# Start-up and tail rework of a hand-synchronised post-LN attention + LoRA kernel: split query-weight load, later LoRA/FFN loads, weight split on the Scalar engine, fewer early score chunks, last LayerNorm on the Vector engine

A Trainium2 kernel in raw Bass, reviewed for correctness before it was run.

## The reference

~~~python
import numpy as np
import jax
import jax.numpy as jnp
def _softmax(x, axis=-1):
    return jax.nn.softmax(x, axis=axis)
def _gelu(x):
    return jax.nn.gelu(x, approximate=True)
def _silu(x):
    return jax.nn.silu(x)
def _sigmoid(x):
    return jax.nn.sigmoid(x)
def _layernorm(x, axis=-1, eps=1e-05):
    m = jnp.mean(x, axis=axis, keepdims=True)
    v = jnp.var(x, axis=axis, keepdims=True)
    return (x - m) / jnp.sqrt(v + eps)
def _scatter_add(tgt, idx, src, axis=0):
    return tgt.at[idx].add(src)
def _segment_sum(src, seg, n):
    return jax.ops.segment_sum(src, seg, n)
kernel_name = 'mk_seq_postln_d1_jaxref_r8_7c0e26'
def setup_inputs(seed: int=0):
    np.random.seed(seed)
    _w = jnp.asarray
    def _L0_attn_setup():
        import jax, jax.numpy as jnp
        import numpy as np
        B, T, D = (1, 256, 512)
        H, G = (32, 8)
        HD = D // H
        REP = H // G
        KV_DIM = 2 * HD * G
        key = jax.random.key(seed)
        k0, k1, k2, k3 = jax.random.split(key, 4)
        x = jax.random.normal(k0, (B, T, D), dtype=jnp.float32)
        Wq = jax.random.normal(k1, (D, D), dtype=jnp.float32) * 0.02
        Wkv = jax.random.normal(k2, (D, KV_DIM), dtype=jnp.float32) * 0.02
        Wo = jax.random.normal(k3, (D, D), dtype=jnp.float32) * 0.02
        bo = jnp.zeros((D,), dtype=jnp.float32)
        return {'x': x, 'Wq': Wq, 'Wkv': Wkv, 'Wo': Wo, 'bo': bo}
    _L0_attn_in = _L0_attn_setup()
    def _L0_ffn_setup():
        import jax, jax.numpy as jnp
        import numpy as np
        B_, S, D_IN, D_OUT = (4, 256, 512, 512)
        N, RANK, ALPHA = (8, 16, 32)
        SCALE = ALPHA / RANK
        key = jax.random.key(seed)
        kx, ka, kb, kw, kbias = jax.random.split(key, 5)
        x = jax.random.normal(kx, (B_, S, D_IN), dtype=jnp.float32)
        lora_A = jax.random.normal(ka, (N, RANK, D_IN), dtype=jnp.float32) * (1.0 / np.sqrt(D_IN))
        lora_B = jax.random.normal(kb, (N, D_OUT, RANK), dtype=jnp.float32) * (1.0 / np.sqrt(RANK))
        W = jax.random.normal(kw, (D_OUT, D_IN), dtype=jnp.float32) * (1.0 / np.sqrt(D_IN))
        bias = jax.random.normal(kbias, (D_OUT,), dtype=jnp.float32) * 0.01
        lora_weights = jnp.full((N,), 1.0 / N, dtype=jnp.float32)
        return {'x': x, 'lora_A': lora_A, 'lora_B': lora_B, 'W': W, 'bias': bias, 'lora_weights': lora_weights}
    _L0_ffn_in = _L0_ffn_setup()
    _d = {'L0_attn_x': _L0_attn_in['x'], 'L0_attn_Wq': _L0_attn_in['Wq'], 'L0_attn_Wkv': _L0_attn_in['Wkv'], 'L0_attn_Wo': _L0_attn_in['Wo'], 'L0_attn_bo': _L0_attn_in['bo'], 'L0_ffn_lora_A': _L0_ffn_in['lora_A'], 'L0_ffn_lora_B': _L0_ffn_in['lora_B'], 'L0_ffn_W': _L0_ffn_in['W'], 'L0_ffn_bias': _L0_ffn_in['bias'], 'L0_ffn_lora_weights': _L0_ffn_in['lora_weights']}
    _x0 = _d['L0_attn_x']
    _d['L0_attn_x'] = jax.random.normal(jax.random.fold_in(jax.random.key(seed), 1), (1, 1024, 512), dtype=_x0.dtype)
    del _x0
    return _d
def reference(L0_attn_x, L0_attn_Wq, L0_attn_Wkv, L0_attn_Wo, L0_attn_bo, L0_ffn_lora_A, L0_ffn_lora_B, L0_ffn_W, L0_ffn_bias, L0_ffn_lora_weights):
    def _L0_attn_ref(x, Wq, Wkv, Wo, bo):
        import jax, jax.numpy as jnp
        import numpy as np
        B, T, D = (1, 256, 512)
        H, G = (32, 8)
        HD = D // H
        REP = H // G
        KV_DIM = 2 * HD * G
        b, t, d = x.shape
        q = jnp.dot(x, Wq).reshape(b, t, H, HD).transpose(0, 2, 1, 3)
        kv = jnp.dot(x, Wkv).reshape(b, t, G, 2, HD).transpose(2, 3, 0, 1, 4)
        k, v = (kv[:, 0], kv[:, 1])
        k = jnp.broadcast_to(k[:, :, None], (G, b, REP, t, HD)).reshape(b, H, t, HD)
        v = jnp.broadcast_to(v[:, :, None], (G, b, REP, t, HD)).reshape(b, H, t, HD)
        scores = jnp.einsum('bhqd,bhkd->bhqk', q, k)
        causal = jnp.triu(jnp.ones((t, t), dtype=bool), 1)
        scores = jnp.where(causal[None, None], -jnp.inf, scores)
        weights = jax.nn.softmax(scores * (1.0 / HD ** 0.5), axis=-1)
        ctx = jnp.einsum('bhqk,bhkd->bhqd', weights, v)
        ctx = ctx.transpose(0, 2, 1, 3).reshape(b, t, d)
        return jnp.dot(ctx, Wo) + bo
    def _L0_ffn_ref(x, lora_A, lora_B, W, bias, lora_weights):
        import jax, jax.numpy as jnp
        import numpy as np
        B_, S, D_IN, D_OUT = (4, 256, 512, 512)
        N, RANK, ALPHA = (8, 16, 32)
        SCALE = ALPHA / RANK
        h = jnp.einsum('bsd,nrd->nbsr', x, lora_A)
        coef = (SCALE * lora_weights)[:, None, None]
        lora_out = jnp.einsum('nbsr,nor->bso', h, lora_B * coef)
        base = jnp.einsum('bsd,od->bso', x, W) + bias
        return base + lora_out
    x = L0_attn_x
    x = _layernorm(x + _L0_attn_ref(x, L0_attn_Wq, L0_attn_Wkv, L0_attn_Wo, L0_attn_bo), axis=-1)
    x = _layernorm(x + _L0_ffn_ref(x, L0_ffn_lora_A, L0_ffn_lora_B, L0_ffn_W, L0_ffn_bias, L0_ffn_lora_weights), axis=-1)
    return x
_drawn_inputs = setup_inputs
def setup_inputs(seed=0):
    import zlib
    import numpy as np
    out = dict(_drawn_inputs(seed))
    spreads = {'L0_attn_bo': (0.0, 0.1), 'L0_ffn_lora_weights': (0.125, 0.2)}
    factors = {'L0_attn_Wq': 8.0, 'L0_attn_Wkv': 3.362, 'L0_attn_Wo': 3.759, 'L0_ffn_bias': 8.0}
    for name, (base, spread) in spreads.items():
        noise = np.random.default_rng([zlib.crc32(name.encode()), seed]).standard_normal(out[name].shape)
        drawn = base * np.exp(spread * noise) if base else spread * noise
        out[name] = jnp.asarray(drawn.astype(out[name].dtype))
    for name, factor in factors.items():
        out[name] = (out[name] * factor).astype(out[name].dtype)
    return out
~~~

## The kernel before

This version passed the check below.

Parts that the change does not touch are left out, as marked.

~~~python
import numpy as np
import concourse.bass as bass
from concourse import mybir
from contextlib import ExitStack
F32 = mybir.dt.float32
F32R = mybir.dt.float32r
BF16 = mybir.dt.bfloat16
ACT = mybir.ActivationFunctionType
ALU = mybir.AluOpType
AX = mybir.AxisListType.X
P = 128
LOWEST = -3.0e38
EPS = 1e-5
ONE_ONE = float(np.array([0x3F803F80], np.uint32).view(np.float32)[0])
ALPHA = 32
def postln_kernel(nc, x, wq, wkv, wo, bo, lora_a, lora_b, w, bias, lora_w, out):
    _, T, D = x.shape
    N_LORA, RANK, _ = lora_a.shape
    HD = 16
    H = D // HD
    G = wkv.shape[1] // (2 * HD)
    REP = H // G
    NC = D // P
    NT = T // P
    HT = T // 2
    TB = HT // P
    KD = G * HD
    HC = P // HD
    SCALE = 1.0 / HD ** 0.5
    LORA_SCALE = ALPHA / RANK
    assert KD == P and N_LORA * RANK == P and D == HT == 512 and REP == 4 and NC == TB == 4
    NPART = 3
    ROWS = 6 * HD
    NROW = ROWS + NPART
    NU = 2 * G
    CYCLES = [(u, kb) for u in range(NU) for kb in range(TB * (1 + u // G))]
    FIRST = [CYCLES.index((u, 0)) for u in range(NU)]
    NCYC = len(CYCLES)
    LEAD = 3
    SLOTS = 5
    NP_BUF = 3
# ... lines 42 to 48 left out
    CHUNKS = []
# ... lines 50 to 54 left out
    UNIT_CHUNKS = [sum(1 for ch in CHUNKS if ch[0] < u) for u in range(NU + 1)]
# ... lines 56 to 60 left out
    COST = [0]
# ... lines 62 to 65 left out
    ROWS_AT = {rows_cycle(u): u for u in range(1, NU)}
# ... lines 67 to 69 left out
    SCORE_BANKS = [0]
    for c in range(NCYC):
        SCORE_BANKS.append(SCORE_BANKS[-1] + len(heads_in_banks(score_width(c))))
    PLAN_A = [(("xT", 0, c), 0) for c in range(NC)]
    PLAN_A += [(("K", 0, 0), 0), (("Q", 0, 0), 0), (("V", 0, 0), 0), (("Q", 0, 1), 0), (("VT", 0, 0), 0)]
    PLAN_A += [(("xT", 1, c), 0) for c in range(NC)]
    PLAN_A += [(("Q", 0, 2), 5), (("K", 1, 0), 11), (("V", 1, 0), 15), (("Q", 0, 3), 20), (("VT", 1, 0), 22)]
    JOBS = [job for job, _ in PLAN_A]
    NJOB_A = len(JOBS)
    ROWS0_AFTER = 15
    LATER = [("Q", 1, c) for c in range(NC)] + [("bT", 0, 0)] + [("WE", 0, c) for c in range(NC)]
    JOBS += LATER
    JOB = {job: n for n, job in enumerate(JOBS)}
    RING = 4
    BLOCK_CYCLES = 2 * 2 * TB
    BY_ACT = ("V", "VT")
    PROJ = [j for j in JOBS if j[0] in ("K", "Q")]
    PROJ_A = sum(1 for j in JOBS[:NJOB_A] if j in PROJ)
# ... lines 88 to 93 left out
    DVE_KINDS = ("xT", "K", "Q", "bT", "WE")
    HIGH_KINDS = ("xT", "K", "Q", "WE")
    STEPS = [(kind, b, 0) for b in range(TB) for kind in ("T1a", "T1b", "T2", "WO", "T3", "FF")]
    FILL = dict(zip((3, 7, 11, 15, 18, 19, 23, 27, 30), LATER))
# ... lines 98 to 101 left out
    EARLY = [("T1a", TB + i, 0) for i in range(TB)]
    FILL.update(zip((86, 88, 91, 92), EARLY))
    FILL = dict(sorted(FILL.items()))
    assert len(FILL) == len(LATER + STEPS + EARLY) and max(FILL) < NCYC - 2 and not set(FILL) & set(ROWS_AT)
    assert list(FILL) == sorted(FILL)
    POOL_AT = {c + 1: [("low", PROJ.index(job))] for c, job in FILL.items() if job in PROJ}
    for b in range(TB):
        POOL_AT.setdefault(4 * b + 9, []).append(("x", b))
        POOL_AT.setdefault(4 * b + 19, []).append(("wo", b))
        POOL_AT.setdefault(FIRST[G] + b, []).append(("x", TB + b))
        c = [c for c, job in FILL.items() if job == ("WO", b, 0)][0] + 2
        while (c - FIRST[G]) % (2 * TB) not in (0, 1, 2):
            c += 1
        POOL_AT.setdefault(c, []).append(("bias", b))
    WO_HIGH_AT = [4 * c + 17 for c in range(NC)]
    PE_FILL = {"T1a": 520, "T1b": 520, "T2": 520, "T3": 520, "bT": 520, "WE": 1700}
    DVE_FILL = {"T1a": 700, "T1b": 700, "T2": 600, "T3": 600, "bT": 600, "WE": 600, "Q": 950, "WO": 1850, "FF": 1850}
    def pe_time(c):
        kind = FILL[c][0] if c in FILL else None
        return REP * score_width(c) * (1 + 1.1) / 2.4 + (PE_FILL.get(kind, 2600) if kind else 0)
    def dve_time(c):
        return DVE_FILL[FILL[c - 1][0]] if c - 1 in FILL else 0
    def level(chunks, cycles):
        total = COST[chunks[-1] + 1] - COST[chunks[0]]
        low, high = 0.0, 9.0
        for _ in range(40):
            ratio = (low + high) / 2
            room = [max(0.0, 1000 * ratio - 0.5 * dve_time(c) + 0.2 * pe_time(c)) for c in cycles]
            low, high = (low, ratio) if sum(room) > total else (ratio, high)
        done, due = 0.0, []
        for r in room:
            done += r
            due.append(sum(1 for n in chunks if COST[n + 1] - COST[chunks[0]] <= done + 1))
        due[-1] = len(chunks)
        return [chunks[0] + d for d in due]
    START_UNITS = 2
    TURN = FIRST[G] - LEAD
    DUE = [UNIT_CHUNKS[START_UNITS]]
    DUE += level(range(UNIT_CHUNKS[START_UNITS], UNIT_CHUNKS[G + 1]), range(TURN))
    for u in range(G + 1, NU):
        DUE += level(range(UNIT_CHUNKS[u], UNIT_CHUNKS[u + 1]), range(FIRST[u - 1] - LEAD, FIRST[u] - LEAD))
    DUE += [len(CHUNKS)] * (NCYC + 1 - len(DUE))
    for u in range(1, NU):
        for c in range(rows_cycle(u), NCYC):
            DUE[c] = max(DUE[c], UNIT_CHUNKS[u + 1])
    def chunks_of_cycle(c):
        lot = range(DUE[c], DUE[c + 1])
        return [lot[len(lot) * q // 4:len(lot) * (q + 1) // 4] for q in range(4)]
    MAX_BANKS, ST_BANKS = 3, 3
    PV_BANK, MISC = 6, 7
# ... lines 152 to 184 left out
    LONG = ("Q", "WO", "FF")
    CHUNK_BANK, CHUNK_BEHIND, MISC_BANK, MISC_BEHIND = place_banks()
    B0 = TB
    TURNED = [job for c, job in FILL.items() if job[0] in ("T1a", "T1b")]
    TURNED = [(b, int(kind == "T1b")) for kind, b, _ in TURNED] + [(TB + i, 1) for i in range(TB)]
    def turned(b, k):
        return TURNED.index((b, k)) + 1
    TAIL = [("T1b", 0), ("T1b", 1), ("T2", 0), ("T1b", 2), ("T2", 1), ("WO", 0), ("T1b", 3), ("T2", 2), ("WO", 1),
            ("T2", 3), ("WO", 2), ("T3", 0), ("WO", 3), ("T3", 1), ("FF", 0), ("T3", 2), ("FF", 1), ("T3", 3),
            ("FF", 2), ("FF", 3)]
    TAIL_ACT = [("T2", 0), ("T2", 1), ("T2", 2), ("N1", 0), ("T2", 3), ("N1", 1), ("T3", 0), ("N1", 2), ("T3", 1),
                ("N1", 3), ("T3", 2), ("N2", 0), ("T3", 3), ("N2", 1), ("N2", 2), ("N2", 3)]
    TAIL_POOL = [("root", 0), ("bias", 0), ("root", 1), ("bias", 1), ("root", 2), ("root", 3), ("root", 0),
                 ("bias", 2), ("root", 1), ("bias", 3), ("root", 2), ("root", 3)]
    def tail_bank(kind, i):
        return {"T1b": i, "T2": 4 + i % 2, "T3": 4 + i % 2, "WO": 6 + i % 2, "FF": i}[kind]
    ctx = ExitStack()
    with ctx:
        def sb(name, shape, dt=F32):
            return ctx.enter_context(nc.sbuf_tensor(name, shape, dt))
        def sem(name):
            return ctx.enter_context(nc.semaphore(name))
        WIDE = SCORE_BANKS[rows_cycle(NU - 1) + 1]
        X = sb("X", [P, NT, D])
        RAW = sb("RAW", [P, NU, HT])
# ... lines 210 to 212 left out
        XT = sb("XT", [P, 2, NC, T], F32R)
        WE = XT[:, 0, :, 0:D]
        WEL = XT[:, 1, :, 0:D]
        CT = XT[:, :, :, D:D + 2 * P].rearrange("p a c (b t) -> p b a c t", b=2)
        X1T = XT[:, :, :, D + 2 * P:D + 4 * P].rearrange("p a c (b t) -> p b a c t", b=2)
        WQ = sb("WQ", [P, 2, NC, D + 2 * KD], F32R)
        QS = sb("QS", [P, SLOTS, REP, HT], BF16)
        KS = sb("KS", [P, G, T], BF16)
        VX = sb("VX", [P, NT, G, 2 * HD])
        PB = sb("PB", [P, NP_BUF, REP, HT])
# ... lines 223 to 227 left out
        Z = sb("Z", [P, HT], BF16)
        scrap = sb("scrap", [P, 2, HT], BF16)
        coef = sb("coef", [P, N_LORA])
        MX = sb("MX", [P, 2, TB, REP, 2])
        NM = sb("NM", [P, 2, TB, REP])
        NM2 = sb("NM2", [P, 2, TB, REP])
        NMP = sb("NMP", [P, 2, TB, NPART, REP], BF16)
        NMR = sb("NMR", [P, 2, HT], BF16)
# ... lines 236 to 241 left out
        TC = sb("TC", [P, 9, D])
        CTX = [TC[:, 0, :], TC[:, 1, :]]
# ... lines 244 to 246 left out
        OUT = [TC[:, 6, :], TC[:, 7, :]]
# ... lines 248 to 260 left out
        NORM = {job: n for n, job in enumerate(norm_order)}
        PS = ctx.enter_context(nc.psum_tensor("PS", [P, 8, 512], F32))
        scr_q = nc.dram_tensor("scr_q", (2, NC, NPART, P, HT), BF16).ap()
        scr_k = nc.dram_tensor("scr_k", (2, NPART, KD, HT), BF16).ap()
        zeros = sem("zeros")
        x_in = [[sem(f"x_in{h}{c}") for c in range(NC)] for h in range(2)]
        wkv_in, wq_in, ab_in, w_in, wo_in, bo_in = (sem(n) for n in (
            "wkv_in", "wq_in", "ab_in", "w_in", "wo_in", "bo_in"))
        consts = sem("consts")
        job_done = sem("job_done")
        job_freed = sem("job_freed")
        v_read = sem("v_read")
        act_copied = sem("act_copied")
        wk_split = sem("wk_split")
        wv_high, wv_split = sem("wv_high"), sem("wv_split")
        wq_high, wq_split = sem("wq_high"), sem("wq_split")
        b_scaled = sem("b_scaled")
        wo_high, wo_split = sem("wo_high"), sem("wo_split")
        rest_split = sem("rest_split")
        parts_ready = sem("parts_ready")
        parts_out = [sem(f"parts_out{b}") for b in range(2)]
# ... lines 282 to 319 left out
        MISC_ORDER = [("rows", 0, 0)] + [FILL[c] if c in FILL else ("rows", ROWS_AT[c], 0)
                                         for c in range(NCYC) if c in FILL or c in ROWS_AT]
        FREED_BY_JOB = set(MISC_ORDER)
# ... lines 323 to 330 left out
        block = ctx.enter_context(nc.Block())
        @block.sync
        def _(sp):
            for c in range(NC):
                sp.dma_start(X[:, 0:TB, c * P:(c + 1) * P], x_v[0][:, :, c * P:(c + 1) * P]).then_inc(x_in[0][c], 16)
            sp.dma_start(wkv_raw, wkv.rearrange("(c p) n -> p c n", p=P)).then_inc(wkv_in, 16)
            sp.dma_start(wq_raw, wq.rearrange("(c p) n -> p c n", p=P)).then_inc(wq_in, 16)
            for c in range(NC):
                sp.dma_start(X[:, TB:NT, c * P:(c + 1) * P], x_v[1][:, :, c * P:(c + 1) * P]).then_inc(x_in[1][c], 16)
            sp.dma_start(bo_bc, bo.partition_broadcast(P)).then_inc(bo_in, 16)
            sp.dma_start(bias_bc[:, :], bias.partition_broadcast(P)).then_inc(bo_in, 16)
            def parts_to_dram(n):
                kind, h, c = PROJ[n]
                sp.wait_ge(parts_ready, n + 1)
                dst = scr_k[h] if kind == "K" else scr_q[h, c]
                sp.dma_start(dst.rearrange("a p t -> p a t"), parts[:, n % 2, :, :])\
                    .then_inc(parts_out[n % 2], 16)
            def parts_landed(n):
                sp.wait_ge(parts_out[n % 2], 16 * (n // 2 + 1))
            def load_keys(h, groups, landed):
                parts_landed(PROJ.index(("K", h, 0)))
                src = scr_k[h].rearrange("a (d g) t -> a d g t", g=G)[:, :, groups, :]
                for k, a in enumerate((0, 0, 0, 1, 1, 2)):
                    sp.dma_start(KS[k * HD:(k + 1) * HD, groups, h * HT:(h + 1) * HT], src[a]).then_inc(landed, 16)
            def load_queries(u):
                h, g = divmod(u, G)
                slot = u % SLOTS
                c, j0 = divmod(g * REP, HC)
                if u >= SLOTS:
                    sp.wait_ge(scores, SCORE_BANKS[FIRST[u - SLOTS + 1]])
                parts_landed(PROJ.index(("Q", h, c)))
                row = 0
# ... lines 363 to 367 left out
            def move_maxima(u):
                sp.wait_ge(nm_rows, u + 1)
                for a in range(NPART):
                    sp.dma_start(QS[ROWS + a:ROWS + a + 1, u % SLOTS, :, :], NMR[a * REP:(a + 1) * REP, u % 2, :])\
                        .then_inc(nm_in, 16)
            def store(b):
                sp.wait_ge(out_ready, b + 1)
                sp.dma_start(out_v[b], OUT[b % 2]).then_inc(out_done[b % 2], 16)
            for n in range(PROJ_A):
                if JOB[PROJ[n]] == ROWS0_AFTER + 1:
# ... lines 378 to 380 left out
                    load_keys(0, slice(0, 2), ks_first)
                    load_queries(0)
                    load_queries(1)
                    load_keys(0, slice(2, G), ks_in[0])
                if n == 2:
                    sp.dma_start(wo_raw, wo.rearrange("(c p) n -> p c n", p=P)).then_inc(wo_in, 16)
                    sp.wait_ge(wq_split, NC)
                    sp.dma_start(w_raw, w.rearrange("(c p) n -> p c n", p=P)).then_inc(w_in, 16)
                    sp.dma_start(a_raw, lora_a.rearrange("n r d -> (n r) d")).then_inc(ab_in, 16)
                    for c in range(NC):
                        sp.dma_start(b_raw[:, c, :, :], lora_b[:, c * P:(c + 1) * P, :]
                                     .rearrange("n p r -> p n r")).then_inc(ab_in, 16)
                    sp.dma_start(coef[:, :], lora_w.partition_broadcast(P)).then_inc(ab_in, 16)
                if n == 3:
                    load_queries(2)
                    load_queries(3)
                if n == 4:
                    load_queries(4)
            load_keys(1, slice(0, G), ks_in[1])
            for cyc, (u, kb) in enumerate(CYCLES):
                if kb == 0 and 1 <= u and u + SLOTS - 1 < NU:
                    load_queries(u + SLOTS - 1)
                if FILL.get(cyc) in PROJ:
                    parts_to_dram(PROJ.index(FILL[cyc]))
                if cyc in ROWS_AT:
                    move_maxima(ROWS_AT[cyc])
                if cyc - 1 in FILL and FILL[cyc - 1][0] == "FF":
                    store(FILL[cyc - 1][1])
            for b in range(TB, NT):
                store(b)
            for s in range(2):
                sp.wait_ge(out_done[s], 16 * (NT // 2))
        @block.gpsimd
        def _(pool):
            step = [0]
            def link(ins):
                step[0] += 1
                ins.then_inc(pool_step, 1)
                pool.wait_ge(pool_step, step[0])
            def constant(ins, n):
                ins.then_inc(consts, 1)
                pool.wait_ge(consts, n)
            def low_part(n):
                pool.wait_ge(rest_split, n + 1)
                s = n % 2
                nc.gpsimd.tensor_tensor(parts[:, s, 2, :], rest[:, s, :], parts[:, s, 1, :], ALU.subtract)\
# ... lines 427 to 436 left out
            def wq_low(k):
                pool.wait_ge(wq_high, k + 1)
                nc.gpsimd.tensor_tensor(wq_part(1, k), wq_part_raw(k), wq_part(0, k).bitcast(F32),
                                        ALU.subtract).then_inc(wq_split, 1)
            wq_low(0)
            wq_low(1)
            wq_low(2)
            wq_low(3)
            constant(nc.gpsimd.memset(VX[:, :, :, HD:2 * HD], 1.0), 5)
            constant(nc.gpsimd.memset(KS[ROWS:NROW, :, :].rearrange("p g t -> p (g t)").bitcast(F32), ONE_ONE), 6)
            for n in range(2, PROJ_A):
                low_part(n)
            pool.wait_ge(ab_in, 16 * (NC + 2))
            for c in range(NC):
                nc.gpsimd.tensor_tensor(b_raw[:, c, :, :], b_raw[:, c, :, :],
                                        coef[:, :].unsqueeze(2).broadcast_to([P, N_LORA, RANK]),
                                        ALU.mult).then_inc(b_scaled, 1)
            pool.wait_ge(bo_in, 32)
            def residual_input(b):
                pool.wait_ge(job_done, JOB[("xT", 1, NC - 1)] + 1)
                nc.gpsimd.tensor_tensor(X[:, b, :], X[:, b, :], bo_bc, ALU.add).then_inc(xr_ready, 1)
            def split_wo(c):
                pool.wait_ge(wo_high, c + 1)
                nc.gpsimd.tensor_tensor(WQ[:, 1, c, 0:D], wo_raw[:, c, :], WQ[:, 0, c, 0:D].bitcast(F32),
                                        ALU.subtract).then_inc(wo_split, 1)
            roots = [0]
            def root():
                n = roots[0]
                roots[0] += 1
                pool.wait_ge(ln_var, n + 1)
                s = slice(n % 4, n % 4 + 1)
                link(nc.gpsimd.tensor_scalar(mv[:, n % 4, 1:2], mv[:, n % 4, 1:2], EPS, None, ALU.add))
                link(nc.gpsimd.tensor_tensor(rstd[:, s], mv[:, n % 4, 1:2], minus_half[:, 0:1], ALU.pow))
                nc.gpsimd.tensor_scalar(shift[:, s], mv[:, n % 4, 0:1], rstd[:, s], -1.0, ALU.mult, ALU.mult)                    .then_inc(ln_root, 1)
            def add_bias(b):
                pool.wait_ge(x1_ready, b + 1)
                if b >= 2:
                    pool.wait_ge(y2_read, b - 1)
                nc.gpsimd.tensor_tensor(X1B[b % 2], X1[b % 2], bias_bc[:, :], ALU.add).then_inc(x1b_ready, 1)
            for cyc, (u, kb) in enumerate(CYCLES):
                d = kb - TB * half_of(u)
                if d >= 0:
                    for pair in range(2):
                        pool.wait_ge(probs, SCORE_BANKS[cyc] + -(-(2 * pair + 2) // heads_per_bank(score_width(cyc))))
                        blk = PB[:, cyc % NP_BUF, 2 * pair:2 * pair + 2, d * P:(d + 1) * P]
                        nc.gpsimd.affine_select(out=blk, in_=blk, compare_op=ALU.is_ge, fill=0.0, base=0,
                                                pattern=[[0, 2], [1, P]], channel_multiplier=-1)\
                            .then_inc(masked, 1)
                        if pair == 1 and cyc - 1 in FILL and FILL[cyc - 1][0] in ("WO", "FF"):
                            root()
                elif cyc - 1 in FILL and FILL[cyc - 1][0] in ("WO", "FF"):
                    root()
                for job in POOL_AT.get(cyc, []):
                    {"low": low_part, "x": residual_input, "wo": split_wo, "bias": add_bias}[job[0]](job[1])
            for kind, i in TAIL_POOL:
                if kind == "root":
                    root()
                else:
                    add_bias(B0 + i)
        @block.scalar
        def _(act):
            def act_job(n):
                kind, h, c = JOBS[n]
                if kind == "bT":
                    return
                act.wait_ge(job_done, n + 1)
                if kind == "V":
                    nc.scalar.activation(vT, job_bank(n), ACT.Copy).then_inc(v_read, 1)
                elif kind == "VT":
                    nc.scalar.activation(VX[:, h * TB:(h + 1) * TB, :, 0:HD],
                                         job_bank(n).rearrange("p (b g d) -> p b g d", b=TB, d=HD), ACT.Copy)\
                        .then_inc(v_read, 1)
                elif kind == "xT":
                    half = slice(h * HT, (h + 1) * HT)
                    nc.scalar.activation(XT[:, 0, c, half], job_bank(n), ACT.Copy).then_inc(act_copied, 1)
                elif kind == "WE":
                    nc.scalar.activation(WE[:, c, :], job_bank(n), ACT.Copy).then_inc(act_copied, 1)
                else:
                    m = PROJ.index((kind, h, c))
                    if m >= 2:
                        act.wait_ge(parts_out[m % 2], 16 * (m // 2))
                    nc.scalar.activation(parts[:, m % 2, 0, :], job_bank(n), ACT.Copy).then_inc(act_copied, 1)
            def middle_part(n):
                act.wait_ge(*freed(PROJ[n]))
                nc.scalar.activation(parts[:, n % 2, 1, :], rest[:, n % 2, :], ACT.Copy).then_inc(rest_split, 1)
            def turn_rows(u):
                act.wait_ge(nm_turned, u + 1)
                if u >= 2:
                    act.wait_ge(nm_in, 16 * NPART * (u - 1))
                nc.scalar.activation(NMR[0:NPART * REP, u % 2, :], PS[0:NPART * REP, MISC_BANK["rows", u, 0], :],
                                     ACT.Copy)\
                    .then_inc(nm_rows, 1)
            def evacuate(u):
                last = FIRST[u + 1] if u + 1 < NU else NCYC
                act.wait_ge(pv_done, last)
                if u >= G + 4:
                    act.wait_ge(wo_split, NC)
                nc.scalar.activation(RAW[:, u, :], PS[:, PV_BANK, :], ACT.Copy).then_inc(raw_out, 1)
            def context_high(b, bank):
                act.wait_ge(t2_done, b + 1)
                if b >= 2:
                    act.wait_ge(wo_done, b - 1)
                nc.scalar.activation(CT[:, b % 2, 0, :, :], blocks(PS[:, bank, :]), ACT.Copy).then_inc(ct_hi, 1)
            def x1_high(b, bank):
                act.wait_ge(t3_done, b + 1)
                if b >= 2:
                    act.wait_ge(ffn_done, b - 1)
                nc.scalar.activation(X1T[:, b % 2, 0, :, :], blocks(PS[:, bank, :]), ACT.Copy).then_inc(x1_hi, 1)
            def scaled(result, n, ready):
                s = slice(n % 4, n % 4 + 1)
                act.wait_ge(ln_root, n + 1)
                nc.scalar.activation(result, Y(n), ACT.Identity, bias=shift[:, s], scale=rstd[:, s])                    .then_inc(ready, 1)
            def first_norm(b):
                if b >= 2:
                    act.wait_ge(x1b_ready, b - 1)
                    act.wait_ge(t3_done, b - 1)
                scaled(X1[b % 2], NORM["WO", b], x1_ready)
            def second_norm(b):
                if b >= 2:
                    act.wait_ge(out_done[b % 2], 16 * (b // 2))
                scaled(OUT[b % 2], NORM["FF", b], out_ready)
            def wq_high_half(k):
                act.wait_ge(wq_in, 16)
                nc.scalar.activation(wq_part(0, k), wq_part_raw(k), ACT.Copy).then_inc(wq_high, 1)
            def wo_high_half(c):
                act.wait_ge(wo_in, 16)
                act.wait_ge(job_done, JOB[("Q", 1, NC - 1)] + 1)
                nc.scalar.activation(WQ[:, 0, c, 0:D], wo_raw[:, c, :], ACT.Copy).then_inc(wo_high, 1)
            for n in range(NJOB_A):
                act_job(n)
                if JOBS[n] in PROJ:
                    middle_part(PROJ.index(JOBS[n]))
                if n == NC - 1:
                    act.wait_ge(wkv_in, 16)
                    nc.scalar.activation(WQ[:, 0, :, D + KD:D + 2 * KD].rearrange("p c (g d) -> p c g d", d=HD),
                                         wkv_v[:, :, 1, :, :], ACT.Copy).then_inc(wv_high, 1)
                    wq_high_half(0)
                    wq_high_half(1)
                if n == NC + 1:
                    wq_high_half(2)
                    wq_high_half(3)
                if n == ROWS0_AFTER:
                    turn_rows(0)
            for cyc, (u, kb) in enumerate(CYCLES):
                d = max(0, kb - TB * half_of(u))
                if cyc >= NP_BUF:
                    act.wait_ge(pv_done, cyc - NP_BUF + 1)
                for k, heads in enumerate(heads_in_banks(HT - d * P)):
                    e = SCORE_BANKS[cyc] + k
                    act.wait_ge(scores, e + 1)
                    nc.scalar.activation(PB[:, cyc % NP_BUF, heads[0]:heads[-1] + 1, d * P:HT],
                                         PS[:, score_bank(e), 0:len(heads) * (HT - d * P)]
# ... lines 589 to 621 left out
        def _(dve):
            step = [0]
            def link(ins):
                step[0] += 1
                ins.then_inc(dve_step, 1)
                dve.wait_ge(dve_step, step[0])
            def chunk_max(n):
                u, qb, own, heads = CHUNKS[n]
                j0, j1 = heads[0], heads[-1] + 1
                part = MX[:, u % 2, qb, :, :]
                bank = PS[:, CHUNK_BANK[n], :]
                dve.wait_ge(max_scores, n + 1)
                if not own:
                    nc.vector.tensor_reduce(part[:, j0:j1, 0:1], bank, AX, ALU.max).then_inc(max_read, 1)
                    return
                width = (qb + 1) * P
                bank = bank[:, 0:len(heads) * width].rearrange("p (j t) -> p j t", t=width)
                if n >= 2:
                    dve.wait_ge(max_read, n - 1)
                for j in heads:
                    last = nc.vector.tensor_tensor_reduce(
# ... lines 643 to 648 left out
            def finish_maxima(u):
                par = u % 2
                dve.wait_ge(max_read, UNIT_CHUNKS[u + 1])
                link(nc.vector.tensor_reduce(NM[:, par, :, :], MX[:, par, :, :, :], AX, ALU.max, negate=True))
                if u >= 2:
                    dve.wait_ge(nm_turned, u - 1)
                link(nc.vector.tensor_copy(NMP[:, par, :, 0, :], NM[:, par, :, :]))
                link(nc.vector.tensor_tensor(NM2[:, par, :, :], NM[:, par, :, :], NMP[:, par, :, 0, :],
                                             ALU.subtract))
                link(nc.vector.tensor_copy(NMP[:, par, :, 1, :], NM2[:, par, :, :]))
                nc.vector.tensor_tensor(NMP[:, par, :, 2, :], NM2[:, par, :, :], NMP[:, par, :, 1, :],
                                        ALU.subtract).then_inc(nm_parts, 1)
            def dve_job(n):
                kind, h, c = JOBS[n]
# ... lines 663 to 665 left out
                if kind == "bT":
                    dve.wait_ge(job_done, n + 1)
                else:
                    dve.wait_ge(act_copied, nth(JOBS[n], HIGH_KINDS))
                if kind == "xT":
                    half = slice(h * HT, (h + 1) * HT)
                    nc.vector.tensor_tensor(XT[:, 1, c, half], bank, XT[:, 0, c, half].bitcast(F32),
                                            ALU.subtract).then_inc(job_freed, 1)
                elif kind in ("K", "Q"):
                    m = PROJ.index((kind, h, c))
# ... lines 676 to 678 left out
                    if m < 2:
                        dve.wait_ge(rest_split, m + 1)
                        dve.wait_ge(*freed(JOBS[n]))
                        nc.vector.tensor_tensor(parts[:, s, 2, :], rest[:, s, :], parts[:, s, 1, :], ALU.subtract)\
                            .then_inc(parts_ready, 1)
                elif kind == "bT":
                    nc.vector.tensor_scalar(bT, bank, LORA_SCALE, None, ALU.mult).then_inc(job_freed, 1)
                elif kind == "WE":
                    nc.vector.tensor_tensor(WEL[:, c, :], bank, WE[:, c, :].bitcast(F32), ALU.subtract)\
                        .then_inc(job_freed, 1)
            def normalise_context(b, k, bank):
                n = turned(b, k) - 1
                dve.wait_ge(t1_done, n + 1)
                heads = PS[:, bank, :].rearrange("p (h e) -> p h e", e=2 * HD)
                if k == 0 and 2 <= b < TB:
                    dve.wait_ge(t2_done, b - 1)
                link(nc.vector.reciprocal(rec[:, n % 4, :], heads[:, :, HD]))
                nc.vector.tensor_tensor(CTX[place_of(b)][:, k * D // 2:(k + 1) * D // 2].rearrange("p (h d) -> p h d", d=HD),
                                        heads[:, :, 0:HD], rec[:, n % 4, :].unsqueeze(2)
                                        .broadcast_to([P, H // 2, HD]), ALU.mult).then_inc(ctx_ready, 1)
            def context_low(b, bank):
                dve.wait_ge(ct_hi, b + 1)
                nc.vector.tensor_tensor(CT[:, b % 2, 1, :, :], blocks(PS[:, bank, :]),
                                        CT[:, b % 2, 0, :, :].bitcast(F32), ALU.subtract).then_inc(ct_ready, 1)
            def x1_low(b, bank):
                dve.wait_ge(x1_hi, b + 1)
                nc.vector.tensor_tensor(X1T[:, b % 2, 1, :, :], blocks(PS[:, bank, :]),
                                        X1T[:, b % 2, 0, :, :].bitcast(F32), ALU.subtract).then_inc(x1t_ready, 1)
            residuals = [0, 0]
            def y_free(n):
                m = n - 1 if n < 2 * TB else n - 4
                if m >= 0 and (n < 2 * TB or m >= 2 * TB):
                    dve.wait_ge(x1_ready, sum(1 for kind, _ in norm_order[:m + 1] if kind == "WO"))
                    dve.wait_ge(out_ready, sum(1 for kind, _ in norm_order[:m + 1] if kind == "FF"))
            def moments(n):
                s = n % 4
                for read, count in zip((y1_read, y2_read), residuals):
                    if count:
                        dve.wait_ge(read, count)
                link(nc.vector.bn_stats(stats[:, s, :], Y(n)))
                nc.vector.bn_aggr(mv[:, s, :], stats[:, s, :]).then_inc(ln_var, 1)
            def first_residual(b, bank):
                n = NORM["WO", b]
                y_free(n)
                dve.wait_ge(wo_done, b + 1)
                dve.wait_ge(xr_ready, b + 1)
                nc.vector.tensor_tensor(Y(n), PS[:, bank, :], X[:, b, :], ALU.add).then_inc(y1_read, 1)
                residuals[0] += 1
            def second_residual(b, bank):
                n = NORM["FF", b]
                y_free(n)
                dve.wait_ge(ffn_done, b + 1)
                dve.wait_ge(x1b_ready, b + 1)
                nc.vector.tensor_tensor(Y(n), PS[:, bank, :], X1B[b % 2], ALU.add).then_inc(y2_read, 1)
                residuals[1] += 1
            nc.vector.memset(Z[:, :], 0.0).then_inc(zeros, 1)
            for n in range(NJOB_A):
                for part in range(3):
                    if part == 2:
                        dve_job(n)
                    for k in chunks_of_job(n, part):
                        if k == 0:
                            dve.wait_ge(consts, 3)
                        chunk_max(k)
                if n == NC - 1:
                    dve.wait_ge(wkv_in, 16)
                    keys = wkv_v[:, :, 0, :, :].rearrange("p c g d -> p c d g")
                    hi, lo = (WQ[:, a, :, D:D + KD].rearrange("p c (d g) -> p c d g", g=G) for a in range(2))
                    link(nc.vector.tensor_copy(hi, keys))
                    nc.vector.tensor_tensor(lo, keys, hi.bitcast(F32), ALU.subtract).then_inc(wk_split, 1)
                    dve.wait_ge(wv_high, 1)
                    hi, lo = (WQ[:, a, :, D + KD:D + 2 * KD].rearrange("p c (g d) -> p c g d", d=HD)
                              for a in range(2))
                    nc.vector.tensor_tensor(lo, wkv_v[:, :, 1, :, :], hi.bitcast(F32), ALU.subtract)\
                        .then_inc(wv_split, 1)
            for cyc in range(NCYC):
# ... lines 755 to 783 left out
        def _(pe):
# ... lines 785 to 824 left out
            def pe_job(n, part, parts=3):
# ... lines 826 to 839 left out
                elif kind in ("K", "V", "Q"):
                    if part == 0:
                        pe.wait_ge(*{"K": (wk_split, 1), "V": (wv_split, 1), "Q": (wq_split, c + 1)}[kind])
                        pe.wait_ge(*freed(("xT", h, NC - 1)))
                    col = {"K": D, "V": D + KD, "Q": c * P}[kind]
# ... lines 845 to 851 left out
                elif kind == "bT":
                    if part == 0:
                        pe.wait_ge(b_scaled, NC)
                    for cc in share(part, parts, NC):
                        last = nc.tensor.transpose(bank[:, cc * P:(cc + 1) * P],
                                                   b_raw[:, cc, :, :].rearrange("p n r -> p (n r)"), ident[:, :])
                elif kind == "WE":
                    if part == 0:
                        pe.wait_ge(w_in, 16)
                        pe.wait_ge(*freed(("bT", 0, 0)))
                    for k in share(part, parts, 1 + NC):
# ... lines 863 to 870 left out
            def pe_step(kind, b, bank, part, parts=3):
# ... lines 872 to 903 left out
                if part == parts - 1:
                    last.then_inc(done, 1)
            def run_idle(count):
                for _ in range(count):
                    nc.tensor.matmul(PS[:, MISC, :], Z[:, 0:P], Z[:, :], start=True, stop=True)
            pe.wait_ge(zeros, 1)
            run_idle(9)
            pe.wait_ge(consts, 1)
            for n in range(NJOB_A):
                for part in range(3):
                    pe_job(n, part)
                    for k in chunks_of_job(n, part):
                        chunk_scores(k)
                if n == ROWS0_AFTER:
                    turn_maxima(0)
            for job in JOBS[NJOB_A - RING:NJOB_A]:
                pe.wait_ge(*freed(job))
            pe.wait_ge(consts, 6)
            def fill_part(cyc, part, parts):
                kind, b, _ = job = FILL[cyc]
# ... lines 924 to 970 left out
                                        QS[0:NROW, u % SLOTS, j, d * P:HT], start=True, stop=True)
                if place == heads_per_bank(width) - 1:
                    last.then_inc(scores, 1)
            for cyc, (u, kb) in enumerate(CYCLES):
                if cyc == 0:
                    pe.wait_ge(nm_rows, 1)
                    run_idle(16)
                if kb == 0:
                    pe.wait_ge(nm_in, 16 * NPART * (u + 1))
                lots = chunks_of_cycle(cyc)
                places = REP + sum(len(lot) for lot in lots[1:])
                place = 0
                for j, lot in enumerate(lots):
# ... lines 984 to 1012 left out
_INS = ["L0_attn_x", "L0_attn_Wq", "L0_attn_Wkv", "L0_attn_Wo", "L0_attn_bo", "L0_ffn_lora_A", "L0_ffn_lora_B",
        "L0_ffn_W", "L0_ffn_bias", "L0_ffn_lora_weights"]
_OUTS = [((1, 1024, 512), "float32")]
def kernel(**inputs):
# ... lines 1017 to 1022 left out
    for name in _INS:
        a = _np.ascontiguousarray(inputs[name])
        arrays[f"in_{name}_dram"] = a
        args.append(nc.dram_tensor(f"in_{name}_dram", a.shape, _mybir.dt.from_np(a.dtype), kind="ExternalInput").ap())
    for i, (shape, dtype) in enumerate(_OUTS):
        dt = _mybir.dt.from_np(_np.dtype(dtype))
        args.append(nc.dram_tensor(f"out_{i}_dram", shape, dt, kind="ExternalOutput").ap())
# ... lines 1030 to 1034 left out
~~~

## The change

The change shortens the kernel's head and tail. The query weight arrives in two pieces so that the first 128 columns can be split early. The high half of the key weights moves to the Scalar engine, the LoRA and FFN weights are loaded and scaled inside the attention cycles, and six maxima chunks move from the start-up phase into cycle 0. Idle matmuls are rebalanced to keep TensorE's clock up. The last LayerNorm runs on the Vector engine, with GpSimd supplying only the power.

~~~diff
--- before.py
+++ after.py
@@ -72,9 +72,9 @@
         SCORE_BANKS.append(SCORE_BANKS[-1] + len(heads_in_banks(score_width(c))))
     PLAN_A = [(("xT", 0, c), 0) for c in range(NC)]
     PLAN_A += [(("K", 0, 0), 0), (("Q", 0, 0), 0), (("V", 0, 0), 0), (("Q", 0, 1), 0), (("VT", 0, 0), 0)]
     PLAN_A += [(("xT", 1, c), 0) for c in range(NC)]
-    PLAN_A += [(("Q", 0, 2), 5), (("K", 1, 0), 11), (("V", 1, 0), 15), (("Q", 0, 3), 20), (("VT", 1, 0), 22)]
+    PLAN_A += [(("Q", 0, 2), 5), (("K", 1, 0), 11), (("V", 1, 0), 13), (("Q", 0, 3), 15), (("VT", 1, 0), 16)]
     JOBS = [job for job, _ in PLAN_A]
     NJOB_A = len(JOBS)
     ROWS0_AFTER = 15
     LATER = [("Q", 1, c) for c in range(NC)] + [("bT", 0, 0)] + [("WE", 0, c) for c in range(NC)]
@@ -112,8 +112,10 @@
         c = [c for c, job in FILL.items() if job == ("WO", b, 0)][0] + 2
         while (c - FIRST[G]) % (2 * TB) not in (0, 1, 2):
             c += 1
         POOL_AT.setdefault(c, []).append(("bias", b))
+    LORA_AT, W_AT, SCALE_AT = (0, 2, 4, 6), 8, 14
+    POOL_AT.setdefault(SCALE_AT, []).append(("lora", 0))
     WO_HIGH_AT = [4 * c + 17 for c in range(NC)]
     PE_FILL = {"T1a": 520, "T1b": 520, "T2": 520, "T3": 520, "bT": 520, "WE": 1700}
     DVE_FILL = {"T1a": 700, "T1b": 700, "T2": 600, "T3": 600, "bT": 600, "WE": 600, "Q": 950, "WO": 1850, "FF": 1850}
     def pe_time(c):
@@ -135,9 +137,9 @@
         due[-1] = len(chunks)
         return [chunks[0] + d for d in due]
     START_UNITS = 2
     TURN = FIRST[G] - LEAD
-    DUE = [UNIT_CHUNKS[START_UNITS]]
+    DUE = [PLAN_A[-1][1]]
     DUE += level(range(UNIT_CHUNKS[START_UNITS], UNIT_CHUNKS[G + 1]), range(TURN))
     for u in range(G + 1, NU):
         DUE += level(range(UNIT_CHUNKS[u], UNIT_CHUNKS[u + 1]), range(FIRST[u - 1] - LEAD, FIRST[u] - LEAD))
     DUE += [len(CHUNKS)] * (NCYC + 1 - len(DUE))
@@ -192,9 +194,9 @@
     TAIL = [("T1b", 0), ("T1b", 1), ("T2", 0), ("T1b", 2), ("T2", 1), ("WO", 0), ("T1b", 3), ("T2", 2), ("WO", 1),
             ("T2", 3), ("WO", 2), ("T3", 0), ("WO", 3), ("T3", 1), ("FF", 0), ("T3", 2), ("FF", 1), ("T3", 3),
             ("FF", 2), ("FF", 3)]
     TAIL_ACT = [("T2", 0), ("T2", 1), ("T2", 2), ("N1", 0), ("T2", 3), ("N1", 1), ("T3", 0), ("N1", 2), ("T3", 1),
-                ("N1", 3), ("T3", 2), ("N2", 0), ("T3", 3), ("N2", 1), ("N2", 2), ("N2", 3)]
+                ("N1", 3), ("T3", 2), ("N2", 0), ("T3", 3), ("N2", 1), ("N2", 2)]
     TAIL_POOL = [("root", 0), ("bias", 0), ("root", 1), ("bias", 1), ("root", 2), ("root", 3), ("root", 0),
                  ("bias", 2), ("root", 1), ("bias", 3), ("root", 2), ("root", 3)]
     def tail_bank(kind, i):
         return {"T1b": i, "T2": 4 + i % 2, "T3": 4 + i % 2, "WO": 6 + i % 2, "FF": i}[kind]
@@ -271,8 +273,9 @@
         job_freed = sem("job_freed")
         v_read = sem("v_read")
         act_copied = sem("act_copied")
         wk_split = sem("wk_split")
+        wk_high = sem("wk_high")
         wv_high, wv_split = sem("wv_high"), sem("wv_split")
         wq_high, wq_split = sem("wq_high"), sem("wq_split")
         b_scaled = sem("b_scaled")
         wo_high, wo_split = sem("wo_high"), sem("wo_split")
@@ -333,9 +336,11 @@
         def _(sp):
             for c in range(NC):
                 sp.dma_start(X[:, 0:TB, c * P:(c + 1) * P], x_v[0][:, :, c * P:(c + 1) * P]).then_inc(x_in[0][c], 16)
             sp.dma_start(wkv_raw, wkv.rearrange("(c p) n -> p c n", p=P)).then_inc(wkv_in, 16)
-            sp.dma_start(wq_raw, wq.rearrange("(c p) n -> p c n", p=P)).then_inc(wq_in, 16)
+            wq_v = wq.rearrange("(c p) n -> p c n", p=P)
+            sp.dma_start(wq_raw[:, :, 0:P], wq_v[:, :, 0:P]).then_inc(wq_in, 16)
+            sp.dma_start(wq_raw[:, :, P:D], wq_v[:, :, P:D]).then_inc(wq_in, 16)
             for c in range(NC):
                 sp.dma_start(X[:, TB:NT, c * P:(c + 1) * P], x_v[1][:, :, c * P:(c + 1) * P]).then_inc(x_in[1][c], 16)
             sp.dma_start(bo_bc, bo.partition_broadcast(P)).then_inc(bo_in, 16)
             sp.dma_start(bias_bc[:, :], bias.partition_broadcast(P)).then_inc(bo_in, 16)
@@ -383,22 +388,24 @@
                     load_queries(1)
                     load_keys(0, slice(2, G), ks_in[0])
                 if n == 2:
                     sp.dma_start(wo_raw, wo.rearrange("(c p) n -> p c n", p=P)).then_inc(wo_in, 16)
-                    sp.wait_ge(wq_split, NC)
-                    sp.dma_start(w_raw, w.rearrange("(c p) n -> p c n", p=P)).then_inc(w_in, 16)
-                    sp.dma_start(a_raw, lora_a.rearrange("n r d -> (n r) d")).then_inc(ab_in, 16)
-                    for c in range(NC):
-                        sp.dma_start(b_raw[:, c, :, :], lora_b[:, c * P:(c + 1) * P, :]
-                                     .rearrange("n p r -> p n r")).then_inc(ab_in, 16)
-                    sp.dma_start(coef[:, :], lora_w.partition_broadcast(P)).then_inc(ab_in, 16)
                 if n == 3:
                     load_queries(2)
                     load_queries(3)
                 if n == 4:
                     load_queries(4)
             load_keys(1, slice(0, G), ks_in[1])
             for cyc, (u, kb) in enumerate(CYCLES):
+                if cyc in LORA_AT:
+                    c = LORA_AT.index(cyc)
+                    sp.dma_start(b_raw[:, c, :, :], lora_b[:, c * P:(c + 1) * P, :]
+                                 .rearrange("n p r -> p n r")).then_inc(ab_in, 16)
+                if cyc == W_AT:
+                    sp.wait_ge(wq_split, NC)
+                    sp.dma_start(coef[:, :], lora_w.partition_broadcast(P)).then_inc(ab_in, 16)
+                    sp.dma_start(a_raw, lora_a.rearrange("n r d -> (n r) d")).then_inc(ab_in, 16)
+                    sp.dma_start(w_raw, w.rearrange("(c p) n -> p c n", p=P)).then_inc(w_in, 16)
                 if kb == 0 and 1 <= u and u + SLOTS - 1 < NU:
                     load_queries(u + SLOTS - 1)
                 if FILL.get(cyc) in PROJ:
                     parts_to_dram(PROJ.index(FILL[cyc]))
@@ -445,14 +452,15 @@
             constant(nc.gpsimd.memset(VX[:, :, :, HD:2 * HD], 1.0), 5)
             constant(nc.gpsimd.memset(KS[ROWS:NROW, :, :].rearrange("p g t -> p (g t)").bitcast(F32), ONE_ONE), 6)
             for n in range(2, PROJ_A):
                 low_part(n)
-            pool.wait_ge(ab_in, 16 * (NC + 2))
-            for c in range(NC):
-                nc.gpsimd.tensor_tensor(b_raw[:, c, :, :], b_raw[:, c, :, :],
-                                        coef[:, :].unsqueeze(2).broadcast_to([P, N_LORA, RANK]),
-                                        ALU.mult).then_inc(b_scaled, 1)
             pool.wait_ge(bo_in, 32)
+            def scale_lora(_):
+                pool.wait_ge(ab_in, 16 * (NC + 2))
+                for c in range(NC):
+                    nc.gpsimd.tensor_tensor(b_raw[:, c, :, :], b_raw[:, c, :, :],
+                                            coef[:, :].unsqueeze(2).broadcast_to([P, N_LORA, RANK]),
+                                            ALU.mult).then_inc(b_scaled, 1)
             def residual_input(b):
                 pool.wait_ge(job_done, JOB[("xT", 1, NC - 1)] + 1)
                 nc.gpsimd.tensor_tensor(X[:, b, :], X[:, b, :], bo_bc, ALU.add).then_inc(xr_ready, 1)
             def split_wo(c):
@@ -464,8 +472,12 @@
                 n = roots[0]
                 roots[0] += 1
                 pool.wait_ge(ln_var, n + 1)
                 s = slice(n % 4, n % 4 + 1)
+                if n == 2 * NT - 1:
+                    nc.gpsimd.tensor_tensor(rstd[:, s], mv[:, n % 4, 1:2], minus_half[:, 0:1], ALU.pow)\
+                        .then_inc(ln_root, 1)
+                    return
                 link(nc.gpsimd.tensor_scalar(mv[:, n % 4, 1:2], mv[:, n % 4, 1:2], EPS, None, ALU.add))
                 link(nc.gpsimd.tensor_tensor(rstd[:, s], mv[:, n % 4, 1:2], minus_half[:, 0:1], ALU.pow))
                 nc.gpsimd.tensor_scalar(shift[:, s], mv[:, n % 4, 0:1], rstd[:, s], -1.0, ALU.mult, ALU.mult)                    .then_inc(ln_root, 1)
             def add_bias(b):
@@ -486,9 +498,9 @@
                             root()
                 elif cyc - 1 in FILL and FILL[cyc - 1][0] in ("WO", "FF"):
                     root()
                 for job in POOL_AT.get(cyc, []):
-                    {"low": low_part, "x": residual_input, "wo": split_wo, "bias": add_bias}[job[0]](job[1])
+                    {"low": low_part, "lora": scale_lora, "x": residual_input, "wo": split_wo, "bias": add_bias}[job[0]](job[1])
             for kind, i in TAIL_POOL:
                 if kind == "root":
                     root()
                 else:
@@ -555,9 +567,9 @@
                 if b >= 2:
                     act.wait_ge(out_done[b % 2], 16 * (b // 2))
                 scaled(OUT[b % 2], NORM["FF", b], out_ready)
             def wq_high_half(k):
-                act.wait_ge(wq_in, 16)
+                act.wait_ge(wq_in, 16 if k == 0 else 32)
                 nc.scalar.activation(wq_part(0, k), wq_part_raw(k), ACT.Copy).then_inc(wq_high, 1)
             def wo_high_half(c):
                 act.wait_ge(wo_in, 16)
                 act.wait_ge(job_done, JOB[("Q", 1, NC - 1)] + 1)
@@ -567,8 +579,11 @@
                 if JOBS[n] in PROJ:
                     middle_part(PROJ.index(JOBS[n]))
                 if n == NC - 1:
                     act.wait_ge(wkv_in, 16)
+                    nc.scalar.activation(WQ[:, 0, :, D:D + KD].rearrange("p c (d g) -> p c d g", g=G),
+                                         wkv_v[:, :, 0, :, :].rearrange("p c g d -> p c d g"), ACT.Copy)\
+                        .then_inc(wk_high, 1)
                     nc.scalar.activation(WQ[:, 0, :, D + KD:D + 2 * KD].rearrange("p c (g d) -> p c g d", d=HD),
                                          wkv_v[:, :, 1, :, :], ACT.Copy).then_inc(wv_high, 1)
                     wq_high_half(0)
                     wq_high_half(1)
@@ -715,9 +730,18 @@
                 for read, count in zip((y1_read, y2_read), residuals):
                     if count:
                         dve.wait_ge(read, count)
                 link(nc.vector.bn_stats(stats[:, s, :], Y(n)))
-                nc.vector.bn_aggr(mv[:, s, :], stats[:, s, :]).then_inc(ln_var, 1)
+                if n < 2 * NT - 1:
+                    nc.vector.bn_aggr(mv[:, s, :], stats[:, s, :]).then_inc(ln_var, 1)
+                    return
+                link(nc.vector.bn_aggr(mv[:, s, :], stats[:, s, :]))
+                nc.vector.tensor_scalar_add(mv[:, s, 1:2], mv[:, s, 1:2], EPS).then_inc(ln_var, 1)
+                dve.wait_ge(out_done[1], 16 * (NT // 2 - 1))
+                dve.wait_ge(out_ready, NT - 1)
+                dve.wait_ge(ln_root, 2 * NT)
+                nc.vector.tensor_scalar(OUT[1], Y(n), mv[:, s, 0:1], rstd[:, s:s + 1], ALU.subtract, ALU.mult)\
+                    .then_inc(out_ready, 1)
             def first_residual(b, bank):
                 n = NORM["WO", b]
                 y_free(n)
                 dve.wait_ge(wo_done, b + 1)
@@ -743,9 +767,9 @@
                 if n == NC - 1:
                     dve.wait_ge(wkv_in, 16)
                     keys = wkv_v[:, :, 0, :, :].rearrange("p c g d -> p c d g")
                     hi, lo = (WQ[:, a, :, D:D + KD].rearrange("p c (d g) -> p c d g", g=G) for a in range(2))
-                    link(nc.vector.tensor_copy(hi, keys))
+                    dve.wait_ge(wk_high, 1)
                     nc.vector.tensor_tensor(lo, keys, hi.bitcast(F32), ALU.subtract).then_inc(wk_split, 1)
                     dve.wait_ge(wv_high, 1)
                     hi, lo = (WQ[:, a, :, D + KD:D + 2 * KD].rearrange("p c (g d) -> p c g d", d=HD)
                               for a in range(2))
@@ -913,8 +937,10 @@
                 for part in range(3):
                     pe_job(n, part)
                     for k in chunks_of_job(n, part):
                         chunk_scores(k)
+                if n == NC - 1:
+                    run_idle(8)
                 if n == ROWS0_AFTER:
                     turn_maxima(0)
             for job in JOBS[NJOB_A - RING:NJOB_A]:
                 pe.wait_ge(*freed(job))
@@ -973,9 +999,9 @@
                     last.then_inc(scores, 1)
             for cyc, (u, kb) in enumerate(CYCLES):
                 if cyc == 0:
                     pe.wait_ge(nm_rows, 1)
-                    run_idle(16)
+                    run_idle(6)
                 if kb == 0:
                     pe.wait_ge(nm_in, 16 * NPART * (u + 1))
                 lots = chunks_of_cycle(cyc)
                 places = REP + sum(len(lot) for lot in lots[1:])
~~~

## The check

The check is the build for the chip, then a run in the instruction-level simulator with its race detector on. The run must end, and the outputs must be finite and agree with the reference within bounds. The ways it can end:

A. it passes
B. a data race: two accesses to the same memory (SBUF, PSUM or DRAM) that nothing orders, a PSUM bank conflict among them
C. a semaphore race: a wait that different increments can meet, or an increment or clear that is not ordered with a wait and can change what the wait sees
D. deadlock or hang: instructions wait on each other for ever, whether the build finds the cycle, the simulator stops, or the run times out
E. NaN or inf turns up in an output or on the way
F. wrong values: finite, but they differ from the reference by more than the check allows
G. a read of memory that was never written or still holds another tile's data, or an access out of bounds
H. the build refuses the kernel: no space, an operand or instruction that the hardware rules do not allow, or a check of the builder such as low-precision accumulation
I. the chip stops the program with an error

## The review, before the run

**Least trusted: `wq_in`.** The sync engine now issues two loads back to back, `wq_raw[:, :, 0:P]` and `wq_raw[:, :, P:D]`. Both end in `.then_inc(wq_in, 16)`, and nothing between them waits.

The Scalar engine waits `act.wait_ge(wq_in, 16 if k == 0 else 32)`. The total is 32, so the wait for 32 is sound. The wait for 16 is a partial wait while two producers are in flight. It can be met by the second load alone, or by a mixture such as 10 + 6.

The Trainium skill, page "DMA: Bandwidth & Descriptors", says that completion is not FIFO per issuing engine and asks for one semaphore per in-flight transfer. Issue order on the sync queue therefore does not close this.

If the second load's increments meet the wait, `wq_high_half(0)` reads `wq_part_raw(0)` before its columns land. `wq_low(0)` on GpSimd inherits the same weak order through `wq_high`.

The rest of the kernel avoids this pattern:
- `x_in` has one semaphore per chunk.
- `ks_first` is separate from `ks_in[0]`.
- `parts_out` and `out_done` are split by parity.
- `bo_in` and `ab_in` are waited on only at their full totals (32 and 16·6 = 96).

**LoRA and W loads.** The `b_raw` loads at cycles 0, 2, 4 and 6 lost their explicit `wq_split` wait. The sync engine has by then passed `parts_to_dram` for ("Q",0,3). That needs its projection, whose PE job waits `wq_split` ≥ 4, so the order holds transitively. `coef`, `a_raw` and `w_raw` keep the wait. These loads start later with unchanged consumers, so their regions are live for less time.

**Scale at cycle 14.** GpSimd waits `ab_in` ≥ 96. The sync engine issues the last load at cycle 8 and needs nothing GpSimd does after cycle 8, so there is no loop. `bT` at cycle 18 waits `b_scaled` ≥ 4, which also covers `a_raw`.

**Key weights.** ACT writes the high half and increments `wk_high`. DVE waits for it, writes the low half and increments `wk_split`, on which PE waits. ACT does not need DVE here, so there is no loop.

**Chunk plan.** Unit 0 has 1 + 2 + 4 + 4 = 11 chunks, reached at job 14, before `ROWS0_AFTER = 15`. Start-up ends at 16 and `DUE[0]` is 16, so no chunk is skipped or repeated. `DUE[1]` is at least 22. If `rows_cycle(u)` is `FIRST[u] - LEAD`, as `TURN` suggests, unit 1 is complete before its rows at cycle 1. Bank placement is computed in code not shown.

**Idle matmuls.** `run_idle(8)` after job 3 writes bank 7 with no wait. Chunks and misc jobs appear to use banks 0–2 and 7, which leaves 3–6 for the job ring of four. It is safe if so. `run_idle(6)` at cycle 0 sits behind the same waits as before, but the new chunk placement could put a chunk in bank 7. This is a smaller doubt.

**Final norm (n = 15).**
- `bn_aggr` is linked before the EPS add, and the add increments `ln_var` to 16.
- GpSimd writes `rstd` and brings `ln_root` to 16, and DVE waits for exactly `2 * NT`.
- `OUT[1]` was last used by block 5. `out_done[1]` ≥ 48 covers the stores of blocks 1, 3 and 5.
- `out_ready` ≥ 7 orders the DVE increment after ACT's seven, and `("N2", 3)` is gone from `TAIL_ACT`, so the total stays 8.
- (y − mean)·rstd equals the earlier scale-and-shift form.

**`nm_in`.** PE's wait at `FIRST[u]` precedes the next unit's turn, so its partial totals remain ordered.

Numerics, shapes and dtypes look unchanged: the key copy still rounds to float32r, and both pointer scalars are fp32.

Chances: A 24%, B 9%, C 56%, D 4%, E 1%, F 2%, G 2%, H 2%, I 0%.

Forecast: C

## The result

The version failed with a semaphore race.

~~~text
SemaphoreRace: Activation (I-734) waits for semaphore $110 wq_in >= 16, which can be met by SP (I-57) (incremented it to 16) and also by SP (I-58) (incremented it to 32): on hardware the wait may pass after either.
~~~

## The repair

A later version passed the same check. Against the failing version:

~~~diff
--- before.py
+++ after.py
@@ -262,18 +262,19 @@
         norm_order += [(kind, B0 + i) for kind, i in TAIL if kind in ("WO", "FF")]
         NORM = {job: n for n, job in enumerate(norm_order)}
         PS = ctx.enter_context(nc.psum_tensor("PS", [P, 8, 512], F32))
         scr_q = nc.dram_tensor("scr_q", (2, NC, NPART, P, HT), BF16).ap()
         scr_k = nc.dram_tensor("scr_k", (2, NPART, KD, HT), BF16).ap()
         zeros = sem("zeros")
         x_in = [[sem(f"x_in{h}{c}") for c in range(NC)] for h in range(2)]
         wkv_in, wq_in, ab_in, w_in, wo_in, bo_in = (sem(n) for n in (
             "wkv_in", "wq_in", "ab_in", "w_in", "wo_in", "bo_in"))
+        wq_rest_in = sem("wq_rest_in")
         consts = sem("consts")
         job_done = sem("job_done")
         job_freed = sem("job_freed")
         v_read = sem("v_read")
         act_copied = sem("act_copied")
         wk_split = sem("wk_split")
         wk_high = sem("wk_high")
         wv_high, wv_split = sem("wv_high"), sem("wv_split")
         wq_high, wq_split = sem("wq_high"), sem("wq_split")
@@ -333,19 +334,19 @@
         out_v = out.rearrange("a (b p) d -> (a b) p d", p=P)
         block = ctx.enter_context(nc.Block())
         @block.sync
         def _(sp):
             for c in range(NC):
                 sp.dma_start(X[:, 0:TB, c * P:(c + 1) * P], x_v[0][:, :, c * P:(c + 1) * P]).then_inc(x_in[0][c], 16)
             sp.dma_start(wkv_raw, wkv.rearrange("(c p) n -> p c n", p=P)).then_inc(wkv_in, 16)
             wq_v = wq.rearrange("(c p) n -> p c n", p=P)
             sp.dma_start(wq_raw[:, :, 0:P], wq_v[:, :, 0:P]).then_inc(wq_in, 16)
-            sp.dma_start(wq_raw[:, :, P:D], wq_v[:, :, P:D]).then_inc(wq_in, 16)
+            sp.dma_start(wq_raw[:, :, P:D], wq_v[:, :, P:D]).then_inc(wq_rest_in, 16)
             for c in range(NC):
                 sp.dma_start(X[:, TB:NT, c * P:(c + 1) * P], x_v[1][:, :, c * P:(c + 1) * P]).then_inc(x_in[1][c], 16)
             sp.dma_start(bo_bc, bo.partition_broadcast(P)).then_inc(bo_in, 16)
             sp.dma_start(bias_bc[:, :], bias.partition_broadcast(P)).then_inc(bo_in, 16)
             def parts_to_dram(n):
                 kind, h, c = PROJ[n]
                 sp.wait_ge(parts_ready, n + 1)
                 dst = scr_k[h] if kind == "K" else scr_q[h, c]
                 sp.dma_start(dst.rearrange("a p t -> p a t"), parts[:, n % 2, :, :])\
@@ -562,19 +563,19 @@
                 if b >= 2:
                     act.wait_ge(x1b_ready, b - 1)
                     act.wait_ge(t3_done, b - 1)
                 scaled(X1[b % 2], NORM["WO", b], x1_ready)
             def second_norm(b):
                 if b >= 2:
                     act.wait_ge(out_done[b % 2], 16 * (b // 2))
                 scaled(OUT[b % 2], NORM["FF", b], out_ready)
             def wq_high_half(k):
-                act.wait_ge(wq_in, 16 if k == 0 else 32)
+                act.wait_ge(wq_rest_in if k else wq_in, 16)
                 nc.scalar.activation(wq_part(0, k), wq_part_raw(k), ACT.Copy).then_inc(wq_high, 1)
             def wo_high_half(c):
                 act.wait_ge(wo_in, 16)
                 act.wait_ge(job_done, JOB[("Q", 1, NC - 1)] + 1)
                 nc.scalar.activation(WQ[:, 0, c, 0:D], wo_raw[:, c, :], ACT.Copy).then_inc(wo_high, 1)
             for n in range(NJOB_A):
                 act_job(n)
                 if JOBS[n] in PROJ:
                     middle_part(PROJ.index(JOBS[n]))
~~~

## Which parts matter

Each of these was run through the same check:

- only the part of the repair at lines 271 to 271 (from `consts = sem("consts")`) of the failing version: failed with a semaphore race, as before
- the repair without its part at lines 342 to 342 (from `sp.dma_start(wq_raw[:, :, P:D], wq_v[:, :, P:D]).then_inc(wq_in, 16)`) of the failing version: failed with a semaphore race, as before
- the repair without its part at lines 571 to 571 (from `act.wait_ge(wq_in, 16 if k == 0 else 32)`) of the failing version: deadlocked ("DeadlockException: Deadlock detected! / simulate(): machine quiescent with 19 timeline(s) still parked — deadlock: /   core 0 I-1716: parked on SemWait { wait: SyncWait { sync_type: semaphore, id: 120, ant_name: Some("act_copied"), wait_mode: sem_ge_imm, wait_value: Some(5), wait_reg: None }, receive_overhead_ns: 7 }")

## Why

The fault lies in two places that belong together. The sync engine issues two loads in a row, `sp.dma_start(wq_raw[:, :, 0:P], wq_v[:, :, 0:P]).then_inc(wq_in, 16)` and the same for `P:D`. Both add 16 to `wq_in`, and no wait stands between them. The Scalar engine then executes `act.wait_ge(wq_in, 16 if k == 0 else 32)`.

Before the change one load filled the whole of `wq_raw`. The value 16 was then the full total of `wq_in`, and every wait for it was sound. After the change the total is 32, so the wait for 16 in `wq_high_half(0)` is a wait for part of the total. The author's reading of it needs the first 16 counts to be those of the first load, and no line of the code makes that so.

The message says this with the same numbers. Activation waits for `wq_in >= 16`. SP's I-57 brings the count to 16 and I-58 to 32, and either may be the increment that the wait meets. The wait for 32, used for k = 1 to 3, is not named and is sound, since it needs both loads.

The repair has three parts:
- It declares a second semaphore, `wq_rest_in`.
- It moves the second load's increment to it.
- It changes the wait to `act.wait_ge(wq_rest_in if k else wq_in, 16)`.

Each semaphore now has one producer, and each wait asks for that producer's full 16.

In the failing version the wait for 32 also covered the first load for k = 1 to 3. That cover is kept, because the Scalar engine runs `wq_high_half(0)`, with its wait on `wq_in`, before the other three. GpSimd's `wq_low(k)` reads the same raw columns behind `wq_high`, so it takes its order from these waits.

The runs of parts agree:
- The declaration alone changes nothing, and the race is reported as before.
- Without the moved increment, both loads still raise `wq_in` while k = 0 still waits for 16. The race is reported as before. In that variant nothing raises `wq_rest_in`, so k = 1 could never pass, but the failure reported is the race.
- Without the changed wait, `wq_in` ends at 16 and the Scalar engine asks for 32 in `wq_high_half(1)`. This call comes after job 3 (`n == NC - 1`) and before `act_job(4)`, the first key projection.

The last variant's message fits that order. The four "xT" jobs raise `act_copied` to 4, and job 4 would raise it to 5 but lies behind the blocked wait. An instruction parked on `act_copied` at 5 therefore waits for the Scalar engine, which waits for an increment that never comes. `dve_job` has such a wait, but the message does not name the engine of I-1716.

So the moved increment and the new wait are needed together, with the declaration to support them. This is a cure and not a silencing, because the wait can now pass only after the load it stands for. The rest of the change (the `wk_high` copy, the later LoRA loads, the idle matmuls and the last norm) went into the passing version as it stood and has no part in the failure.

No run shows an output value in which columns of `wq_raw` were read too early.

## On a chip

It could do harm on a chip. The Trainium skill, page "DMA: Bandwidth & Descriptors", says that two transfers in flight on one semaphore can meet a wait early, because faster DMA engines' counts from the later transfer fill in for slower engines of the earlier one; it reports stale partitions seen on trn2. Here that would let `wq_high_half(0)` split stale bytes of `wq_raw` into wrong query weights, though how often the timing would allow it is not shown.

## The review in hindsight

The review named the right letter and the right wait. The deciding step was to compare the wait value with the semaphore's new total: 16 of 32, with "two producers are in flight". It also set aside the wait for 32 as sound and pointed to the kernel's own habit of one semaphore per chunk in `x_in`.

One detail is too strong: "It can be met by the second load alone". The skill page it cites says that each engine's increment lands only after every earlier write of that engine. Both loads have 128 partitions as their slowest dimension, which by the same page spreads them over all 16 engines. An engine's count for the second load then comes after its own share of the first. The dangerous case is the mixture, such as the review's 10 + 6, where some engines have finished both loads and others neither.

The doubts about bank 7, under `run_idle(8)` and, with the new chunk placement, under `run_idle(6)`, did not come true: both lines are in the version that passed.

## What to carry to other kernels

When one DMA is split into several, add up the increments on its semaphore again and look at every wait. A wait below the new total is a race unless something orders the transfers, even when one engine issues them back to back. Give each piece that is waited on separately its own semaphore, and move the increment and the wait together: here either one alone failed, with the race or with a deadlock. A wait for the full total of all pieces, like the 32 here, is not open to this race as long as nothing else raises that semaphore.
